# A change to a kernel

A Trainium2 kernel in raw Bass. Each change is traced through the code before it is run; then its result is given, and at the end why.

## The inputs

From the reference program:

~~~python
kernel_name = 'mk_seq_preln_d1_jaxref_r4_16c52b'
_drawn_inputs = setup_inputs
def setup_inputs(seed: int=0):
    np.random.seed(seed)
    _w = jnp.asarray
    def _L0_attn_setup():
        import jax, jax.numpy as jnp
        import numpy as np
        B, N, D = (2, 512, 256)
        H, DH = (16, 64)
        SOFTCLAMP = 50.0
        SCALE = DH ** (-0.5)
        key = jax.random.key(seed)
        ks = jax.random.split(key, 5)
        std = D ** (-0.5)
        return {'x': jax.random.normal(ks[0], (B, N, D), dtype=jnp.float32), 'Wq': jax.random.normal(ks[1], (H * DH, D), dtype=jnp.float32) * std, 'Wk': jax.random.normal(ks[2], (H * DH, D), dtype=jnp.float32) * std, 'Wv': jax.random.normal(ks[3], (H * DH, D), dtype=jnp.float32) * std, 'Wo': jax.random.normal(ks[4], (D, H * DH), dtype=jnp.float32) * std}
    _L0_attn_in = _L0_attn_setup()
    def _L0_ffn_setup():
        import jax, jax.numpy as jnp
        import numpy as np
        D, FF, E, K = (256, 256, 8, 2)
        B, S = (4, 256)
        def _gelu(x):
            return jax.nn.gelu(x, approximate=False)
        key = jax.random.key(seed)
        ks = jax.random.split(key, 12)
        s = 0.02
        return {'x': jax.random.normal(ks[0], (B, S, D), jnp.float32), 'gate_w': jax.random.normal(ks[1], (D, E), jnp.float32) * s, 'gate_b': jnp.zeros((E,), jnp.float32), 'sw1': jax.random.normal(ks[2], (D, FF), jnp.float32) * s, 'sb1': jnp.zeros((FF,), jnp.float32), 'sw2': jax.random.normal(ks[3], (FF, D), jnp.float32) * s, 'sb2': jnp.zeros((D,), jnp.float32), 'w1': jax.random.normal(ks[4], (E, D, FF), jnp.float32) * s, 'b1': jnp.zeros((E, FF), jnp.float32), 'w2': jax.random.normal(ks[5], (E, FF, D), jnp.float32) * s, 'b2': jnp.zeros((E, D), jnp.float32)}
    _L0_ffn_in = _L0_ffn_setup()
    _d = {'L0_attn_x': _L0_attn_in['x'], 'L0_attn_Wq': _L0_attn_in['Wq'], 'L0_attn_Wk': _L0_attn_in['Wk'], 'L0_attn_Wv': _L0_attn_in['Wv'], 'L0_attn_Wo': _L0_attn_in['Wo'], 'L0_ffn_gate_w': _L0_ffn_in['gate_w'], 'L0_ffn_gate_b': _L0_ffn_in['gate_b'], 'L0_ffn_sw1': _L0_ffn_in['sw1'], 'L0_ffn_sb1': _L0_ffn_in['sb1'], 'L0_ffn_sw2': _L0_ffn_in['sw2'], 'L0_ffn_sb2': _L0_ffn_in['sb2'], 'L0_ffn_w1': _L0_ffn_in['w1'], 'L0_ffn_b1': _L0_ffn_in['b1'], 'L0_ffn_w2': _L0_ffn_in['w2'], 'L0_ffn_b2': _L0_ffn_in['b2']}
    _x0 = _d['L0_attn_x']
    _d['L0_attn_x'] = jax.random.normal(jax.random.fold_in(jax.random.key(seed), 1), (16, 512, 256), dtype=_x0.dtype)
    del _x0
    return _d
def setup_inputs(seed=0):
    import zlib
    import numpy as np
    out = dict(_drawn_inputs(seed))
    spreads = {'L0_ffn_gate_b': (0.0, 0.521),
     'L0_ffn_sb1': (0.0, 0.536),
     'L0_ffn_sb2': (0.0, 0.1),
     'L0_ffn_b1': (0.0, 0.8),
     'L0_ffn_b2': (0.0, 0.332)}
    factors = {'L0_ffn_w1': 4.301, 'L0_ffn_w2': 4.011}
    for name, (base, spread) in spreads.items():
        noise = np.random.default_rng([zlib.crc32(name.encode()), seed]).standard_normal(out[name].shape)
        drawn = base * np.exp(spread * noise) if base else spread * noise
        out[name] = jnp.asarray(drawn.astype(out[name].dtype))
    for name, factor in factors.items():
        out[name] = (out[name] * factor).astype(out[name].dtype)
    return out
~~~

## The kernel

This version passes the check below. Parts that the changes do not touch are left out, as marked.

~~~python
from contextlib import ExitStack
import concourse.bass as bass
from concourse import mybir
F32 = mybir.dt.float32
F32R = mybir.dt.float32r
I32 = mybir.dt.int32
ALU = mybir.AluOpType
ACT = mybir.ActivationFunctionType
AX = mybir.AxisListType
P = 128
D = 256
DC = D // P
NSEQ, N = 16, 512
NT = N // P
H, DH = 16, 64
PAIRS = H // 2
HD = H * DH
FF = 256
FC = FF // P
E = 8
NE = E + 1
SOFTCLAMP = 50.0
SCALE = DH ** -0.5
# ... lines 24 to 53 stand in the diff
def block_program(nc, x, wqT, wkT, wvT, woT, gate_w, gate_b_rows, w1s, w1, w2s, w2,
                  b1_cols, b2_twice, sb2_cols, out):
    with ExitStack() as ctx:
        def sb(name, shape, dt=F32, stack=ctx):
            return stack.enter_context(nc.sbuf_tensor(name, shape, dt))
        def ps(name, shape):
# ... lines 60 to 76 stand in the diff
        x_next = sb("x_next", [P, NT, D])
        x_res = sb("x_res", [P, NT, D])
        xnT = [sb(f"xnT{s}", [P, DC, N], F32R) for s in ("h", "l")]
        qkT = [sb(f"qkT{s}", [P, 2, N], F32R) for s in ("h", "l")]
        x2T = qkT
# ... lines 82 to 88 left out
        logit = sb("logit", [P, NT, E])
        row1 = sb("row1", [P, NT, 1])
# ... lines 91 to 95 left out
            prob1 = sb("prob1", [P, 2, N], F32, arena)
# ... lines 97 to 100 left out
        with ExitStack() as arena:
            attnT = sb("attnT", [P, DC, N], F32, arena)
        with ExitStack() as arena:
            hT = [[sb(f"hT{k}{s}", [P, FC, N], F32R, arena) for s in ("h", "l")] for k in range(2)]
# ... lines 105 to 115 stand in the diff
            sb("under_compare", [P, 4 * N], F32, arena)
            greater = sb("greater", [P, NT, E, E], F32, arena)
            equal = sb("equal", [P, NT, E, E], F32, arena)
        def prob(p, u):
            return (prob0[p % 2], prob1, prob2)[u]
        ring = [ps(f"ring{k}", [P, 2, N]) for k in range(2)]
        acc = ps("acc", [P, 2, N])
# ... lines 123 to 131 stand in the diff
        stored = sem("stored")
        ring_full = sem("ring_full")
        act_emptied = sem("act_emptied")
        dve_emptied = sem("dve_emptied")
        turn_hi = sem("turn_hi")
        exp_done = sem("exp_done")
        masked = sem("masked")
        sum_steps = sem("sum_steps")
        den_done = sem("den_done")
        o_steps = sem("o_steps")
# ... lines 142 to 147 stand in the diff
        gate_steps = sem("gate_steps")
        gate_exp = sem("gate_exp")
        turned_gate = sem("turned_gate")
        combine_ready = sem("combine_ready")
        spread = sem("spread")
        h_steps = sem("h_steps")
        y_done = sem("y_done")
        acc_done = sem("acc_done")
# ... lines 156 to 204 stand in the diff
                sp.wait_ge(xnext_loaded, 16)
                sp.wait_ge(out_ready, i + 1)
                sp.dma_start(x_res[:, :, :], x_tiles[i]).then_inc(xres_loaded, 16)
                sp.wait_ge(out_ready, i + 2)
                sp.dma_start(out_tiles[i], x_next[:, :, :]).then_inc(stored, 16)
                stores = sp.to_reg(i * 16 + 16)
                sp.wait_ge(xnext_loaded, 16)
                sp.wait_ge(stored, stores)
        @block.gpsimd
        def _(pool):
# ... lines 215 to 217 left out
            nc.gpsimd.memset(pick_f[:, :, :], 0.0).then_inc(const_ready, 1)
            pool.wait_ge(const_ready, 1)
# ... lines 220 to 223 left out
            nc.gpsimd.affine_select(out=pick_f[:, :, :], in_=pick_f[:, :, :], compare_op=ALU.not_equal,
                                    fill=1.0, base=0, pattern=[[-1, E], [0, P]],
                                    channel_multiplier=1).then_inc(const_ready, 1)
            pool.wait_ge(const_ready, 2)
# ... lines 228 to 233 stand in the diff
                        exps = pool.to_reg(i * 24 + (3 * p + u + 1))
                        pool.wait_ge(const_ready, 3)
                        pool.wait_ge(exp_done, exps)
                        for _, at in SCORE_UNITS[u]:
                            diag = prob(p, u)[:, :, at:at + P]
                            last = nc.gpsimd.affine_select(out=diag, in_=diag, compare_op=ALU.is_ge, fill=0.0,
                                                           base=0, pattern=[[0, 2], [1, P]],
                                                           channel_multiplier=-1)
                        last.then_inc(masked, 1)
# ... lines 243 to 246 left out
                    nc.gpsimd.tensor_tensor(key_sum[:, :, :], t0[:, :, P:N], t13[:, :, 0:N - P],
                                            ALU.add).then_inc(sum_steps, 1)
                    pool.wait_ge(sum_steps, i * 24 + 3 * p + 1)
                    nc.gpsimd.tensor_tensor(key_sum[:, :, P:], key_sum[:, :, P:], t2[:, :, :],
                                            ALU.add).then_inc(sum_steps, 1)
                    pool.wait_ge(sum_steps, i * 24 + 3 * p + 2)
                    nc.gpsimd.tensor_tensor(key_sum[:, :, 2 * P:], key_sum[:, :, 2 * P:], t13[:, :, N - P:],
# ... lines 254 to 272 stand in the diff
                def exponentiate(n):
                    _, p, u = RING[n]
                    cols = prob(p, u)[:, :, :]
                    act.wait_ge(act_emptied, i * ACT_TURN + (ACT_FIRST + emptied(n)[0]))
                    nc.scalar.activation(cols, cols, ACT.Exp, scale=SOFTCLAMP).then_inc(exp_done, 1)
                waiting = None
                for n, (kind, a, b) in enumerate(RING):
# ... lines 280 to 285 stand in the diff
                        if waiting is not None:
                            exponentiate(waiting)
                        waiting = n
                    elif waiting is not None:
                        exponentiate(waiting)
# ... lines 291 to 300 stand in the diff
                        e = a
                        act.wait_ge(ring_full, full(n))
                        if e >= 1:
                            act.wait_ge(h_steps, i * 26 + (3 * e - 1))
                        for c in range(FC):
                            last = nc.scalar.activation(gelu[:, c, :], slot[:, c, :], ACT.Gelu,
                                                        bias=b1c[:, e, c:c + 1])
                        last.then_inc(act_emptied, 1)
                act.wait_ge(acc_done, i * 2 + 1)
                nc.scalar.activation(yT[:, 0, :], acc[:, 0, :], ACT.Identity,
                                     bias=sb2c[:, 0:1]).then_inc(y_copied, 1)
# ... lines 312 to 319 stand in the diff
                    last = nc.vector.bn_stats(stats[:, t, :], src[:, t, :])
                last.then_inc(ln_steps, 1)
                stats_done = dve.to_reg(steps + 1)
                dve.wait_ge(xnext_loaded, 16)
                dve.wait_ge(ln_steps, stats_done)
                for t in range(NT):
                    last = nc.vector.bn_aggr(mean_var[:, t, :], stats[:, t, :])
                last.then_inc(ln_steps, 1)
# ... lines 328 to 332 left out
                nc.vector.tensor_scalar(rstd[:, :, :].bitcast(I32), var_eps[:, :, :].bitcast(I32), -0.5,
                                        RSQRT_GUESS, ALU.mult, ALU.add).then_inc(ln_steps, 1)
                for k in range(NEWTON):
# ... lines 336 to 342 left out
                    nc.vector.scalar_tensor_tensor(rstd[:, :, :], newton[:, :, :], 1.5, rstd[:, :, :],
                                                   ALU.add, ALU.mult).then_inc(ln_steps, 1)
            def layernorm_apply(src, steps):
                dve.wait_ge(ln_steps, steps + LN_STEPS)
                for t in range(NT):
# ... lines 348 to 386 stand in the diff
                    nc.vector.tensor_tensor(norm[:, :], bank_o[:, :], norm[:, :], ALU.mult).then_inc(o_steps, 1)
                    dve.wait_ge(o_steps, i * 32 + (4 * p + 2))
                    if p >= 1:
                        dve.wait_ge(projected, i * PAIRS + p)
                    nc.vector.tensor_copy(oT[0][:, :], norm[:, :]).then_inc(o_steps, 1)
                    dve.wait_ge(o_steps, i * 32 + (4 * p + 3))
                    nc.vector.tensor_tensor(oT[1][:, :], norm[:, :], oT[0][:, :].bitcast(F32),
                                            ALU.subtract).then_inc(o_steps, 1)
# ... lines 395 to 408 stand in the diff
                normalise(PAIRS - 1)
                dve.wait_ge(projected, i * PAIRS + PAIRS)
                nc.vector.tensor_copy(attnT[:, 1, :], acc[:, 1, :]).then_inc(attn_copied, 1)
                dve.wait_ge(turned_attn, i + 1)
                dve.wait_ge(xres_loaded, i * 16 + 16)
                for k, bank in enumerate((bank_o, bank_d)):
                    half = x_res[:, 2 * k:2 * k + 2, :].rearrange("p t d -> p (t d)")
                    last = nc.vector.tensor_tensor(half, half, bank[:, :], ALU.add)
                last.then_inc(x1_ready, 1)
# ... lines 418 to 438 stand in the diff
                then(nc.vector.reciprocal(row1[:, :, :], row1[:, :, :]))
                then(nc.vector.tensor_tensor(prob8[:, :, :], logit[:, :, :],
                                             row1[:, :, :].to_broadcast([P, NT, E]), ALU.mult))
                shape = [P, NT, E, E]
# ... lines 443 to 451 left out
                then(nc.vector.scalar_tensor_tensor(combine[:, :, :], combine[:, :, :], 2.0, prob8[:, :, :],
                                                    ALU.is_lt, ALU.mult))
                then(nc.vector.tensor_copy(combine2[:, :, 0:E], combine[:, :, :]))
# ... lines 455 to 465 stand in the diff
                        nc.vector.tensor_tensor(gelu[:, :, :], gelu[:, :, :],
                                                bank[:, None, :].to_broadcast([P, FC, N]),
# ... lines 468 to 472 left out
                    nc.vector.tensor_copy(hh[:, :, :], gelu[:, :, :]).then_inc(h_steps, 1)
                    dve.wait_ge(h_steps, i * 26 + (3 * e + 1))
# ... lines 475 to 481 stand in the diff
                dve.wait_ge(turned_y, i + 1)
                for k, bank in enumerate((bank_o, bank_d)):
                    half = slice(2 * k, 2 * k + 2)
                    last = nc.vector.tensor_tensor(x_next[:, half, :].rearrange("p t d -> p (t d)"),
                                                   x_res[:, half, :].rearrange("p t d -> p (t d)"),
                                                   bank[:, :], ALU.add)
                last.then_inc(out_ready, 1)
        @block.tensor
        def _(pe):
            def product(dst, w, m, start, stop):
# ... lines 492 to 509 stand in the diff
                        last = product(slot[:, k, :], [a[:, c, t * P:(t + 1) * P] for a in xnT],
                                       [w[:, c, k * N:(k + 1) * N] for w in w_v], c == 0, c == DC - 1)
                last.then_inc(ring_full, 1)
            pe.wait_ge(const_ready, 3)
            pe.wait_ge(xn_ready, 1)
            turn_tokens(ring[0], x_next)
            pe.wait_ge(lo_split, 1)
            pe.wait_ge(dve_emptied, 1)
            for t in range(NT):
                if t >= 2:
                    pe.wait_ge(act_emptied, t - 1)
                project_v(ring[(t + 1) % 2], t)
# ... lines 522 to 528 stand in the diff
                    return i * ACT_TURN + (ACT_FIRST + k)
                def dves(k):
                    return i * DVE_TURN + (DVE_FIRST + k)
                turn = [0]
                def slot_for(*unit):
                    n = turn[0]
                    assert RING[n] == unit
                    turn[0] += 1
                    if n == 0:
                        pe.wait_ge(act_emptied, acts(0))
                    elif n == 1:
                        pe.wait_ge(dve_emptied, dves(0))
                    elif RING[n - 2][0] in EMPTIED_BY_ACT:
                        pe.wait_ge(act_emptied, acts(emptied(n - 2)[0]))
                    else:
                        pe.wait_ge(dve_emptied, dves(emptied(n - 2)[1]))
                    return ring[n % 2]
                def scores(p, u):
                    slot = slot_for("scores", p, u)
                    if u == 0:
                        n = RING.index(("qk", p, 0)) if p else -1
                        pe.wait_ge(dve_emptied, dves(emptied(n)[1] if p else 0))
                    for j, at in SCORE_UNITS[u]:
                        q = slice(j * P, N)
                        for n, (a, b) in enumerate(((0, 0), (0, 1), (1, 0))):
                            for h in range(2):
                                r = slice(h * DH, (h + 1) * DH)
                                last = pe.matmul(slot[:, h, at:at + N - j * P],
                                                 qkT[a][r, 1, j * P:(j + 1) * P], qkT[b][r, 0, q],
                                                 start=(n == 0), stop=(n == 2))
                    last.then_inc(ring_full, 1)
                def values(p):
                    if p == 0:
                        pe.wait_ge(out_ready, i + 1)
                    else:
                        pe.wait_ge(o_steps, i * 32 + (4 * p - 2))
                    units = [(u, j, at) for u in range(3) for j, at in SCORE_UNITS[u]]
                    for k, (u, j, at) in enumerate(units):
                        pe.wait_ge(masked, i * 24 + (3 * p + u + 1))
                        for h in range(2):
                            f = p * P + h * DH
                            pe.matmul(bank_o[h * DH:(h + 1) * DH, j * P:N], v[:, j, f:f + DH],
                                      prob(p, u)[:, h, at:at + N - j * P],
                                      start=(k == 0), stop=(k == len(units) - 1))
                def denominators(p):
                    pe.wait_ge(sum_steps, i * 24 + (3 * p + 3))
                    for h in range(2):
                        pe.matmul(bank_d[h * DH:(h + 1) * DH, 0:P], ones[:, :],
                                  prob(p, 0)[:, h, 0:P], start=True, stop=True)
                    for h in range(2):
                        last = pe.matmul(bank_d[h * DH:(h + 1) * DH, P:N], ones[:, :], key_sum[:, h, :],
                                         start=True, stop=True)
                    last.then_inc(den_done, 1)
                def project_out(p):
                    pe.wait_ge(o_steps, i * 32 + (4 * p + 4))
                    for c in range(DC):
                        last = product(acc[:, c, :], [w[:, p, c * P:(c + 1) * P] for w in w_o],
                                       [a[:, :] for a in oT], p == 0, p == PAIRS - 1)
                    last.then_inc(projected, 1)
                def turn_back(src, done):
                    for t in range(NT):
                        bank = (bank_o, bank_d)[t // 2]
                        for c in range(DC):
                            at = (t % 2) * D + c * P
                            last = pe.transpose(bank[:, at:at + P], src[:, c, t * P:(t + 1) * P], ident[:, :])
# ... lines 594 to 636 stand in the diff
                    for f in range(FC):
                        for c in range(DC):
                            last = product(slot[:, f, :], [w[:, e, c, f * P:(f + 1) * P] for w in w_1],
                                           [a[:, c, :] for a in x2T], c == 0, c == DC - 1)
                    last.then_inc(ring_full, 1)
# ... lines 642 to 647 left out
                def expert_out(e):
                    pe.wait_ge(h_steps, i * 26 + (3 * e + 2))
                    for c in range(DC):
                        for f in range(FC):
                            last = product(acc[:, c, :], [w[:, e, f, c * P:(c + 1) * P] for w in w_2],
                                           [a[:, f, :] for a in hT[e % 2]], e == 0 and f == 0,
                                           e == NE - 1 and f == FC - 1)
                        if e == NE - 1:
                            last.then_inc(acc_done, 1)
# ... lines 657 to 672 stand in the diff
                                  stop=False)
                for e in range(1, NE):
                    if e + 2 < NE:
# ... lines 676 to 682 stand in the diff
                turn_back(yT, turned_y)
                assert turn[0] == len(RING)
_OUT = "out_dram"
def kernel(L0_attn_x, L0_attn_Wq, L0_attn_Wk, L0_attn_Wv, L0_attn_Wo, L0_ffn_gate_w, L0_ffn_gate_b,
# ... lines 687 to 690 left out
    def laid(a):
        return np.ascontiguousarray(a)
    b1 = np.concatenate([np.asarray(L0_ffn_sb1)[None], np.asarray(L0_ffn_b1)])
    arrays = {
        "x": laid(L0_attn_x),
        "wqT": laid(np.asarray(L0_attn_Wq).T),
        "wkT": laid(np.asarray(L0_attn_Wk).T),
# ... lines 698 to 704 stand in the diff
        "w2": laid(L0_ffn_w2),
        "b1_cols": laid(b1.reshape(NE, FC, P).transpose(2, 0, 1)),
# ... lines 707 to 716 left out
~~~

## The check

Each version is built for the chip and then run in the instruction-level simulator with its race detector on. The run must end, and the outputs must be finite and agree with the reference within bounds. A version can fail by a data race, a semaphore race, a deadlock, NaN or inf, wrong values, a read of memory that it has not written, or a refusal by the build. The simulator fills memory that was never written with NaN and refuses most reads of bytes that still belong to an earlier tile.

## Change 1, to the kernel above

~~~diff
--- before.py
+++ after.py
@@ -24,30 +24,34 @@
 EPS = 1e-5
 RSQRT_GUESS = float(0x5F3759DF)
 NEWTON = 3
-STAGES = 2
 LN_STEPS = 4 + 3 * NEWTON
 SCORE_UNITS = [[(0, 0)], [(1, 0), (3, N - P)], [(2, 0)]]
 UNIT_COLS = [N, N, N // 2]
 def ring_plan():
     units = []
     for p in range(PAIRS):
-        units += [("scores", p, u) for u in range(3)]
         if p + 1 < PAIRS:
-            units.append(("qk", p + 1, 0))
+            units += [("scores", p, 0), ("scores", p, 1), ("scores", p, 2), ("qk", p + 1, 0)]
         else:
-            units.append(("turn1", 0, 0))
+            units += [("scores", p, 0), ("turn1", 0, 0), ("scores", p, 1), ("scores", p, 2)]
     units += [("v", t, 0) for t in range(NT)]
     units += [("turn2", 0, 0), ("gate", 0, 0)]
     units += [("hidden", e, 0) for e in range(NE)]
     units += [("qk", 0, 0)]
     return units
 RING = ring_plan()
+TURN2 = RING.index(("turn2", 0, 0))
 EMPTIED_BY_ACT = ("scores", "v", "hidden")
 ACT_FIRST, DVE_FIRST = NT, 2
 RING_FIRST = ACT_FIRST + DVE_FIRST
 ACT_TURN = sum(k[0] in EMPTIED_BY_ACT for k in RING)
 DVE_TURN = len(RING) - ACT_TURN
 assert len(RING) % 2 == 0 and RING_FIRST % 2 == 0
+HI_PARTS = {"turn1": 1, "qk": 2}
+HI_FIRST = sum(HI_PARTS.values())
+HI_TURN = sum(HI_PARTS.get(k[0], 0) for k in RING)
+def hi_parts(n):
+    return sum(HI_PARTS.get(k[0], 0) for k in RING[:n])
 def emptied(n):
     by_act = sum(k[0] in EMPTIED_BY_ACT for k in RING[:n + 1])
     return by_act, n + 1 - by_act
@@ -60,17 +64,25 @@
             return ctx.enter_context(nc.psum_tensor(name, shape, F32))
         def sem(name):
             return ctx.enter_context(nc.semaphore(name))
-        w_qk = [sb(f"w_qk{s}", [P, 2, DC, HD], F32R) for s in ("h", "l")]
-        w_v = [sb(f"w_v{s}", [P, DC, HD], F32R) for s in ("h", "l")]
-        w_o = [sb(f"w_o{s}", [P, PAIRS, D], F32R) for s in ("h", "l")]
-        w_1 = [sb(f"w_1{s}", [P, NE, DC, FF], F32R) for s in ("h", "l")]
-        w_2 = [sb(f"w_2{s}", [P, NE, FC, D], F32R) for s in ("h", "l")]
-        w_g = [sb(f"w_g{s}", [P, DC, E], F32R) for s in ("h", "l")]
+        GATE = DC * E
+        sizes = {"w_qk": 2 * DC * HD, "w_v": DC * HD, "w_o": PAIRS * D, "w_1": GATE + NE * DC * FF,
+                 "w_2": NE * FC * D}
+        split = {name: [sb(f"{name}h", [P, n], F32R)] for name, n in sizes.items()}
+        with ExitStack() as loads:
+            raw = {name: sb(f"{name}_raw", [P, n], F32, loads) for name, n in sizes.items()}
+        for name, n in sizes.items():
+            split[name].append(sb(f"{name}l", [P, n], F32R))
+        w_qk = [w[:, :].rearrange("p (m c f) -> p m c f", m=2, c=DC) for w in split["w_qk"]]
+        w_v = [w[:, :].rearrange("p (c f) -> p c f", c=DC) for w in split["w_v"]]
+        w_o = [w[:, :].rearrange("p (k d) -> p k d", k=PAIRS) for w in split["w_o"]]
+        w_g = [w[:, 0:GATE + P] for w in split["w_1"]]
+        w_1 = [w[:, GATE:].rearrange("p (e c f) -> p e c f", e=NE, c=DC) for w in split["w_1"]]
+        w_2 = [w[:, :].rearrange("p (e c d) -> p e c d", e=NE, c=FC) for w in split["w_2"]]
         b_2 = [sb(f"b_2{s}", [2 * E, D], F32R) for s in ("h", "l")]
         pick = sb("pick", [2 * E, E, P], F32R)
         b1c = sb("b1c", [P, NE, FC])
         sb2c = sb("sb2c", [P, DC])
-        gate_b = sb("gate_b", [P, E])
+        gate_b = sb("gate_b", [E, 1])
         ident = sb("ident", [P, P])
         ones = sb("ones", [P, DH])
         lower = sb("lower", [P, E, E])
@@ -105,11 +117,12 @@
             gelu = sb("gelu", [P, FC, N], F32, arena)
             combineT = sb("combineT", [2 * E, N], F32R, arena)
         with ExitStack() as arena:
+            sb("under_gateT", [P, 5 * FC * N], F32, arena)
+            gateT = sb("gateT", [E, N], F32, arena)
+        with ExitStack() as arena:
             sb("under_yT", [P, 4 * N], F32, arena)
             yT = sb("yT", [P, DC, N], F32, arena)
         with ExitStack() as arena:
-            stage = [sb(f"stage{k}", [P, 2048], F32, arena) for k in range(STAGES)]
-            small = sb("small", [P, DC * E], F32, arena)
             small2 = sb("small2", [2 * E, D], F32, arena)
             pick_f = sb("pick_f", [2 * E, E, P], F32, arena)
         with ExitStack() as arena:
@@ -123,9 +136,10 @@
         bank_o = ps("bank_o", [P, N])
         bank_d = ps("bank_d", [P, N])
         small_loaded = sem("small_loaded")
-        stage_loaded = [sem(f"stage_loaded{k}") for k in range(STAGES)]
         hi_split = sem("hi_split")
         lo_split = sem("lo_split")
+        expert_hi = sem("expert_hi")
+        expert_lo = sem("expert_lo")
         const_ready = sem("const_ready")
         xnext_loaded = sem("xnext_loaded")
         xres_loaded = sem("xres_loaded")
@@ -142,6 +156,10 @@
         projected = sem("projected")
         attn_copied = sem("attn_copied")
         turned_attn = sem("turned_attn")
+        turned2 = sem("turned2")
+        x2_hi = sem("x2_hi")
+        k_projected = sem("k_projected")
+        turned_logits = sem("turned_logits")
         x1_ready = sem("x1_ready")
         ln_steps = sem("ln_steps")
         xn_ready = sem("xn_ready")
@@ -156,49 +174,40 @@
         y_copied = sem("y_copied")
         turned_y = sem("turned_y")
         out_ready = sem("out_ready")
-        pieces = [
-            ([(wvT.rearrange("(c p) f -> p c f", p=P), 0, 2048)], [w[:, :] for w in w_v], (DC, HD)),
-            ([(wqT.rearrange("(c p) f -> p c f", p=P), 0, 2048)], [w[:, 0] for w in w_qk], (DC, HD)),
-            ([(wkT.rearrange("(c p) f -> p c f", p=P), 0, 2048)], [w[:, 1] for w in w_qk], (DC, HD)),
-            ([(woT.rearrange("(k p) d -> p k d", p=P), 0, 2048)], [w[:, :] for w in w_o], (PAIRS, D)),
+        def rows(a):
+            return a.rearrange("(c p) f -> p c f", p=P)
+        def cols(name, a, b, src):
+            return raw[name][:, a:b].rearrange("p (a b) -> p a b", b=src.shape[2]), src
+        one = DC * FF
+        loads = [
+            cols("w_v", 0, DC * HD, rows(wvT)),
+            cols("w_qk", 0, DC * HD, rows(wqT)),
+            cols("w_qk", DC * HD, 2 * DC * HD, rows(wkT)),
+            cols("w_o", 0, PAIRS * D, rows(woT)),
+            cols("w_1", 0, GATE, rows(gate_w)),
+            cols("w_1", GATE, GATE + one, rows(w1s)),
+            cols("w_1", GATE + one, GATE + NE * one, w1.rearrange("e (c p) f -> p (e c) f", p=P)),
+            cols("w_2", 0, one, rows(w2s)),
+            cols("w_2", one, NE * one, w2.rearrange("e (c p) f -> p (e c) f", p=P)),
         ]
-        for shared, routed, dst in ((w1s, w1, w_1), (w2s, w2, w_2)):
-            one = DC * FF
-            pieces.append((
-                [(shared.rearrange("(c p) f -> p c f", p=P), 0, one),
-                 (routed[0:2].rearrange("e (c p) f -> p (e c) f", p=P), one, 3 * one)],
-                [w[:, 0:3].rearrange("p e c f -> p (e c) f") for w in dst], (3 * DC, FF)))
-            for e0 in (2, 5):
-                pieces.append((
-                    [(routed[e0:e0 + 3].rearrange("e (c p) f -> p (e c) f", p=P), 0, 3 * one)],
-                    [w[:, e0 + 1:e0 + 4].rearrange("p e c f -> p (e c) f") for w in dst], (3 * DC, FF)))
-        NPIECES = len(pieces)
-        NPARTS = [0] * STAGES
-        piece_loaded = []
-        for k, (srcs, _, _) in enumerate(pieces):
-            NPARTS[k % STAGES] += len(srcs)
-            piece_loaded.append(16 * NPARTS[k % STAGES])
-        def staged(k):
-            (a, b) = pieces[k][2]
-            return stage[k % STAGES][:, 0:a * b].rearrange("p (a b) -> p a b", a=a)
+        loaded = [sem(f"loaded{k}") for k in range(len(loads))]
+        attention_parts = [("w_v", 0, DC * HD, 0), ("w_qk", 0, DC * HD, 1),
+                           ("w_qk", DC * HD, 2 * DC * HD, 2), ("w_o", 0, PAIRS * D, 3)]
+        expert_parts = [("w_1", 0, GATE + one, 5), ("w_1", GATE + one, GATE + NE * one, 6),
+                        ("w_2", 0, one, 7), ("w_2", one, NE * one, 8)]
         x_tiles = x.rearrange("s (t p) d -> s p t d", p=P)
         out_tiles = out.rearrange("s (t p) d -> s p t d", p=P)
         block = ctx.enter_context(nc.Block())
         @block.sync
         def _(sp):
             sp.dma_start(x_next[:, :, :], x_tiles[0]).then_inc(xnext_loaded, 16)
-            for k, (srcs, _, _) in enumerate(pieces):
+            for k, (dst, src) in enumerate(loads):
+                sp.dma_start(dst, src).then_inc(loaded[k], 16)
                 if k == 3:
-                    sp.dma_start(small[:, :], gate_w.rearrange("(c p) e -> p c e", p=P)).then_inc(small_loaded, 16)
                     sp.dma_start(small2[:, :], b2_twice).then_inc(small_loaded, 16)
                     sp.dma_start(b1c[:, :, :], b1_cols).then_inc(small_loaded, 16)
                     sp.dma_start(sb2c[:, :], sb2_cols).then_inc(small_loaded, 16)
                     sp.dma_start(gate_b[:, :], gate_b_rows).then_inc(small_loaded, 16)
-                if k >= STAGES:
-                    sp.wait_ge(lo_split, k - STAGES + 1)
-                for src, a, b in srcs:
-                    dst = stage[k % STAGES][:, a:b].rearrange("p (a b) -> p a b", b=src.shape[2])
-                    sp.dma_start(dst, src).then_inc(stage_loaded[k % STAGES], 16)
             sp.wait_ge(ring_full, 1)
             with sp.Fori(0, NSEQ) as i:
                 sp.dma_start(x_next[:, :, :], x_tiles[(i + 1) % NSEQ]).then_inc(xnext_loaded, 16)
@@ -228,6 +237,15 @@
             nc.gpsimd.affine_select(out=pick_f[:, :, :], in_=pick_f[:, :, :], compare_op=ALU.not_equal,
                                     fill=1.0, base=-E, pattern=[[-1, E], [0, P]],
                                     channel_multiplier=1).then_inc(const_ready, 1)
+            for k, (name, a, b, load) in enumerate(expert_parts):
+                if load == 5:
+                    pool.wait_ge(loaded[4], 16)
+                pool.wait_ge(loaded[load], 16)
+                nc.gpsimd.tensor_copy(split[name][0][:, a:b], raw[name][:, a:b]).then_inc(expert_hi, 1)
+                pool.wait_ge(expert_hi, k + 1)
+                nc.gpsimd.tensor_tensor(split[name][1][:, a:b], raw[name][:, a:b],
+                                        split[name][0][:, a:b].bitcast(F32),
+                                        ALU.subtract).then_inc(expert_lo, 1)
             with pool.Fori(0, NSEQ) as i:
                 for p in range(PAIRS):
                     for u in range(3):
@@ -254,19 +272,16 @@
                                             ALU.add).then_inc(sum_steps, 1)
         @block.scalar
         def _(act):
-            def split_hi(k):
-                act.wait_ge(stage_loaded[k % STAGES], piece_loaded[k])
-                nc.scalar.copy(pieces[k][1][0], staged(k)).then_inc(hi_split, 1)
-            for k in range(3):
-                split_hi(k)
+            for name, a, b, load in attention_parts:
+                act.wait_ge(loaded[load], 16)
+                nc.scalar.copy(split[name][0][:, a:b], raw[name][:, a:b]).then_inc(hi_split, 1)
             def copy_v(slot, t, full):
                 act.wait_ge(ring_full, full)
                 nc.scalar.copy(v[:, t, :], slot[:, :, :].rearrange("p a n -> p (a n)")).then_inc(act_emptied, 1)
-            for k in range(3, NPIECES):
-                split_hi(k)
             for t in range(NT):
                 copy_v(ring[(t + 1) % 2], t, t + 2)
-            act.wait_ge(lo_split, NPIECES)
+            act.wait_ge(small_loaded, 16 * 4)
+            act.wait_ge(gate_steps, 2)
             with act.Fori(0, NSEQ) as i:
                 def full(n):
                     return i * len(RING) + (RING_FIRST + n + 1)
@@ -280,6 +295,8 @@
                     slot = ring[n % 2]
                     if kind == "scores":
                         p, u = a, b
+                        if u == 1 and p >= 1:
+                            act.wait_ge(sum_steps, i * 24 + 3 * p)
                         act.wait_ge(ring_full, full(n))
                         nc.scalar.activation(prob(p, u)[:, :, :], slot[:, :, 0:UNIT_COLS[u]],
                                              ACT.Tanh, scale=SCALE / SOFTCLAMP).then_inc(act_emptied, 1)
@@ -291,10 +308,16 @@
                         waiting = None
                     if kind == "v":
                         copy_v(slot, a, full(n))
-                        if a == 1:
+                        if a == 0:
                             act.wait_ge(projected, i * PAIRS + PAIRS)
                             nc.scalar.copy(attnT[:, 0, :], acc[:, 0, :]).then_inc(attn_copied, 1)
                         if a == NT - 1:
+                            for c in range(DC):
+                                if c == 0:
+                                    act.wait_ge(turned2, i + 1)
+                                else:
+                                    act.wait_ge(ring_full, full(TURN2))
+                                nc.scalar.copy(x2T[0][:, c, :], ring[TURN2 % 2][:, c, :]).then_inc(x2_hi, 1)
                             act.wait_ge(gate_steps, i * 12 + 4)
                             nc.scalar.activation(logit[:, :, :], logit[:, :, :], ACT.Exp).then_inc(gate_exp, 1)
                     if kind == "hidden":
@@ -312,8 +335,10 @@
         @block.vector
         def _(dve):
             def split_lo(k):
+                name, a, b, _ = attention_parts[k]
                 dve.wait_ge(hi_split, k + 1)
-                nc.vector.tensor_tensor(pieces[k][1][1], staged(k), pieces[k][1][0].bitcast(F32),
+                nc.vector.tensor_tensor(split[name][1][:, a:b], raw[name][:, a:b],
+                                        split[name][0][:, a:b].bitcast(F32),
                                         ALU.subtract).then_inc(lo_split, 1)
             def layernorm_stats(src, steps):
                 for t in range(NT):
@@ -348,39 +373,42 @@
                     last = nc.vector.tensor_scalar(x_next[:, t, :], src[:, t, :], mean_var[:, t, 0:1],
                                                    rstd[:, t, :], ALU.subtract, ALU.mult)
                 last.then_inc(xn_ready, 1)
-            def empty_split(dst, slot, full, his):
+            def split_hi_lo(dst, src, his):
+                nc.vector.tensor_copy(dst[0], src).then_inc(turn_hi, 1)
+                dve.wait_ge(turn_hi, his)
+                return nc.vector.tensor_tensor(dst[1], src, dst[0].bitcast(F32), ALU.subtract)
+            def empty_turned(slot, full, his):
                 dve.wait_ge(ring_full, full)
-                nc.vector.tensor_copy(dst[0][:, :, :], slot[:, :, :]).then_inc(turn_hi, 1)
-                dve.wait_ge(turn_hi, his)
-                nc.vector.tensor_tensor(dst[1][:, :, :], slot[:, :, :], dst[0][:, :, :].bitcast(F32),
-                                        ALU.subtract).then_inc(dve_emptied, 1)
+                split_hi_lo([a[:, :, :] for a in xnT], slot[:, :, :], his + 1).then_inc(dve_emptied, 1)
+            def empty_qk(slot, full, his, ks):
+                dve.wait_ge(k_projected, ks)
+                split_hi_lo([a[:, 1, :] for a in qkT], slot[:, 1, :], his + 1)
+                dve.wait_ge(ring_full, full)
+                split_hi_lo([a[:, 0, :] for a in qkT], slot[:, 0, :], his + 2).then_inc(dve_emptied, 1)
             dve.wait_ge(xnext_loaded, 16)
             layernorm_stats(x_next, 0)
             layernorm_apply(x_next, 0)
             split_lo(0)
             dve.wait_ge(const_ready, 3)
             nc.vector.tensor_copy(pick[:, :, :], pick_f[:, :, :]).then_inc(out_ready, 1)
-            empty_split(xnT, ring[0], 1, 1)
-            split_lo(1)
-            split_lo(2)
-            dve.wait_ge(small_loaded, 16 * 5)
-            g3 = small[:, :].rearrange("p (c e) -> p c e", c=DC)
-            nc.vector.tensor_copy(w_g[0][:, :, :], g3)
+            empty_turned(ring[0], 1, 0)
+            for k in range(1, len(attention_parts)):
+                split_lo(k)
+            dve.wait_ge(small_loaded, 16 * 4)
             nc.vector.tensor_copy(b_2[0][:, :], small2[:, :]).then_inc(gate_steps, 1)
             dve.wait_ge(gate_steps, 1)
-            nc.vector.tensor_tensor(w_g[1][:, :, :], g3, w_g[0][:, :, :].bitcast(F32), ALU.subtract)
             nc.vector.tensor_tensor(b_2[1][:, :], small2[:, :], b_2[0][:, :].bitcast(F32),
                                     ALU.subtract).then_inc(gate_steps, 1)
             dve.wait_ge(gate_steps, 2)
-            for k in range(3, NPIECES):
-                split_lo(k)
-            empty_split(qkT, ring[1], RING_FIRST, 2)
+            empty_qk(ring[1], RING_FIRST, 1, 1)
             with dve.Fori(0, NSEQ) as i:
                 def full(n):
                     return i * len(RING) + (RING_FIRST + n + 1)
                 def his(n):
-                    return i * (DVE_TURN - 1) + (DVE_FIRST + emptied(n)[1] - (n > RING.index(("gate", 0, 0))))
+                    return i * HI_TURN + (HI_FIRST + hi_parts(n))
                 def normalise(p):
+                    if p >= 1:
+                        dve.wait_ge(o_steps, i * 32 + 4 * p)
                     dve.wait_ge(den_done, i * 8 + (p + 1))
                     nc.vector.reciprocal(norm[:, :], bank_d[:, :]).then_inc(o_steps, 1)
                     dve.wait_ge(o_steps, i * 32 + (4 * p + 1))
@@ -395,14 +423,14 @@
                 for p in range(PAIRS):
                     if p == 6:
                         layernorm_apply(x_next, i * (2 * LN_STEPS) + LN_STEPS)
+                    if p + 1 == PAIRS:
+                        n = RING.index(("turn1", 0, 0))
+                        empty_turned(ring[n % 2], full(n), his(n))
                     if p >= 1:
                         normalise(p - 1)
                     if p + 1 < PAIRS:
                         n = RING.index(("qk", p + 1, 0))
-                        empty_split(qkT, ring[n % 2], full(n), his(n))
-                    else:
-                        n = RING.index(("turn1", 0, 0))
-                        empty_split(xnT, ring[n % 2], full(n), his(n))
+                        empty_qk(ring[n % 2], full(n), his(n), i * PAIRS + (p + 2))
                     if p == 5:
                         dve.wait_ge(xnext_loaded, i * 16 + 32)
                         layernorm_stats(x_next, i * (2 * LN_STEPS) + LN_STEPS)
@@ -418,21 +446,24 @@
                 dve.wait_ge(x1_ready, i + 1)
                 layernorm_stats(x_res, i * (2 * LN_STEPS) + 2 * LN_STEPS)
                 layernorm_apply(x_res, i * (2 * LN_STEPS) + 2 * LN_STEPS)
-                n = RING.index(("turn2", 0, 0))
-                empty_split(x2T, ring[n % 2], full(n), his(n))
+                for c in range(DC):
+                    dve.wait_ge(x2_hi, i * DC + (c + 1))
+                    last = nc.vector.tensor_tensor(x2T[1][:, c, :], ring[TURN2 % 2][:, c, :],
+                                                   x2T[0][:, c, :].bitcast(F32), ALU.subtract)
+                last.then_inc(dve_emptied, 1)
                 n = RING.index(("gate", 0, 0))
-                gates = ring[n % 2][:, 0, 0:NT * E].rearrange("p (t e) -> p t e", t=NT)
+                dve.wait_ge(ring_full, full(n))
+                nc.vector.tensor_scalar(gateT[:, :], ring[n % 2][0:E, 0, :], gate_b[:, :], None,
+                                        ALU.add).then_inc(dve_emptied, 1)
+                gates = bank_d[:, 0:NT * E].rearrange("p (t e) -> p t e", t=NT)
                 step = [0]
                 def then(ins):
                     step[0] += 1
                     ins.then_inc(gate_steps, 1)
                     dve.wait_ge(gate_steps, i * 12 + (2 + step[0]))
-                dve.wait_ge(ring_full, full(n))
-                nc.vector.tensor_tensor(logit[:, :, :], gates, gate_b[:, None, :].to_broadcast([P, NT, E]),
-                                        ALU.add).then_inc(dve_emptied, 1)
-                dve.wait_ge(dve_emptied, i * DVE_TURN + (DVE_FIRST + emptied(n)[1]))
-                then(nc.vector.tensor_reduce(row1[:, :, :], logit[:, :, :], AX.X, ALU.max))
-                then(nc.vector.tensor_tensor(logit[:, :, :], logit[:, :, :],
+                dve.wait_ge(turned_logits, i + 1)
+                then(nc.vector.tensor_reduce(row1[:, :, :], gates, AX.X, ALU.max))
+                then(nc.vector.tensor_tensor(logit[:, :, :], gates,
                                              row1[:, :, :].to_broadcast([P, NT, E]), ALU.subtract))
                 dve.wait_ge(gate_exp, i + 1)
                 then(nc.vector.tensor_reduce(row1[:, :, :], logit[:, :, :], AX.X, ALU.add))
@@ -455,11 +486,12 @@
                 then(nc.vector.tensor_tensor(combine2[:, :, E:], combine[:, :, :],
                                              combine2[:, :, 0:E].bitcast(F32), ALU.subtract))
                 assert step[0] == 12
-                dve.wait_ge(turned_gate, i + 1)
-                nc.vector.tensor_copy(combineT[:, :], bank_d[0:2 * E, :]).then_inc(combine_ready, 1)
                 for e in range(NE):
                     n = RING.index(("hidden", e, 0))
                     dve.wait_ge(act_emptied, i * ACT_TURN + (ACT_FIRST + emptied(n)[0]))
+                    if e == 1:
+                        dve.wait_ge(turned_gate, i + 1)
+                        nc.vector.tensor_copy(combineT[:, :], bank_d[0:2 * E, :]).then_inc(combine_ready, 1)
                     if e >= 1:
                         bank = bank_o if e % 2 else bank_d
                         dve.wait_ge(spread, i * 8 + e)
@@ -475,7 +507,7 @@
                     nc.vector.tensor_tensor(hl[:, :, :], gelu[:, :, :], hh[:, :, :].bitcast(F32),
                                             ALU.subtract).then_inc(h_steps, 1)
                 n = RING.index(("qk", 0, 0))
-                empty_split(qkT, ring[n % 2], full(n), his(n))
+                empty_qk(ring[n % 2], full(n), his(n), i * PAIRS + (PAIRS + 1))
                 dve.wait_ge(acc_done, i * 2 + 2)
                 nc.vector.tensor_scalar(yT[:, 1, :], acc[:, 1, :], sb2c[:, 1:2], None,
                                         ALU.add).then_inc(y_copied, 1)
@@ -492,18 +524,20 @@
                 pe.matmul(dst, w[0], m[0], start=start, stop=False)
                 pe.matmul(dst, w[0], m[1], start=False, stop=False)
                 return pe.matmul(dst, w[1], m[0], start=False, stop=stop)
-            def turn_tokens(slot, src):
+            def turn_tokens(slot, src, first=None):
                 for c in range(DC):
                     for t in range(NT):
                         last = pe.transpose(slot[:, c, t * P:(t + 1) * P], src[:, t, c * P:(c + 1) * P],
                                             ident[:, :])
+                    if first is not None and c == 0:
+                        last.then_inc(first, 1)
                 last.then_inc(ring_full, 1)
             def project_qk(slot, p):
-                for m in range(2):
+                for m in (1, 0):
                     for c in range(DC):
                         last = product(slot[:, m, :], [w[:, m, c, p * P:(p + 1) * P] for w in w_qk],
                                        [a[:, c, :] for a in xnT], c == 0, c == DC - 1)
-                last.then_inc(ring_full, 1)
+                    last.then_inc(k_projected if m else ring_full, 1)
             def project_v(slot, t):
                 for k in range(2):
                     for c in range(DC):
@@ -522,7 +556,7 @@
             pe.wait_ge(lo_split, 3)
             pe.wait_ge(act_emptied, NT - 1)
             project_qk(ring[1], 0)
-            pe.wait_ge(lo_split, NPIECES)
+            pe.wait_ge(lo_split, len(attention_parts))
             pe.wait_ge(gate_steps, 2)
             with pe.Fori(0, NSEQ) as i:
                 def acts(k):
@@ -594,43 +628,44 @@
                     last.then_inc(done, 1)
                 for p in range(PAIRS):
                     scores(p, 0)
+                    if p + 1 == PAIRS:
+                        slot = slot_for("turn1", 0, 0)
+                        pe.wait_ge(xn_ready, i * 2 + 2)
+                        turn_tokens(slot, x_next)
+                    scores(p, 1)
                     if p >= 1:
                         denominators(p - 1)
-                    scores(p, 1)
                     if 2 <= p < PAIRS - 1:
                         project_out(p - 2)
                     scores(p, 2)
                     if p + 1 < PAIRS:
                         project_qk(slot_for("qk", p + 1, 0), p + 1)
                     else:
-                        slot = slot_for("turn1", 0, 0)
-                        pe.wait_ge(xn_ready, i * 2 + 2)
-                        turn_tokens(slot, x_next)
                         project_out(p - 2)
                     values(p)
                 last_pair = PAIRS - 1
+                denominators(last_pair)
                 slot = slot_for("v", 0, 0)
                 n = RING.index(("turn1", 0, 0))
                 pe.wait_ge(dve_emptied, dves(emptied(n)[1]))
                 project_v(slot, 0)
-                denominators(last_pair)
                 project_out(last_pair - 1)
+                project_out(last_pair)
                 project_v(slot_for("v", 1, 0), 1)
-                project_out(last_pair)
-                project_v(slot_for("v", 2, 0), 2)
                 pe.wait_ge(attn_copied, i * 2 + 2)
                 turn_back(attnT, turned_attn)
+                project_v(slot_for("v", 2, 0), 2)
                 project_v(slot_for("v", 3, 0), 3)
                 slot = slot_for("turn2", 0, 0)
                 pe.wait_ge(xn_ready, i * 2 + 3)
-                turn_tokens(slot, x_next)
+                turn_tokens(slot, x_next, turned2)
                 slot = slot_for("gate", 0, 0)
+                pe.wait_ge(expert_lo, len(expert_parts))
                 n = RING.index(("turn2", 0, 0))
                 pe.wait_ge(dve_emptied, dves(emptied(n)[1]))
-                for t in range(NT):
-                    for c in range(DC):
-                        last = product(slot[:, 0, t * E:(t + 1) * E], [a[:, c, t * P:(t + 1) * P] for a in x2T],
-                                       [w[:, c, :] for w in w_g], c == 0, c == DC - 1)
+                for c in range(DC):
+                    last = product(slot[:, 0, :], [w[:, c * E:c * E + P] for w in w_g],
+                                   [a[:, c, :] for a in x2T], c == 0, c == DC - 1)
                 last.then_inc(ring_full, 1)
                 def hidden(e):
                     slot = slot_for("hidden", e, 0)
@@ -657,16 +692,24 @@
                     if e < NE - 1:
                         last.then_inc(y_done, 1)
                 hidden(0)
+                n = RING.index(("gate", 0, 0))
+                copied = pe.to_reg(dves(emptied(n)[1]))
+                pe.wait_ge(const_ready, 3)
+                pe.wait_ge(dve_emptied, copied)
+                for t in range(NT):
+                    last = pe.transpose(bank_d[:, t * E:(t + 1) * E], gateT[:, t * P:(t + 1) * P],
+                                        ident[0:E, 0:E])
+                last.then_inc(turned_logits, 1)
                 hidden(1)
+                hidden(2)
                 pe.wait_ge(gate_steps, i * 12 + (2 + 12))
                 for t in range(NT):
                     last = pe.transpose(bank_d[0:2 * E, t * P:(t + 1) * P], combine2[:, t, :].bitcast(F32),
                                         ident[:, :])
                 last.then_inc(turned_gate, 1)
-                hidden(2)
+                expert_out(0)
                 pe.wait_ge(combine_ready, i + 1)
                 spread_weight(1)
-                expert_out(0)
                 for c in range(DC):
                     for w in b_2:
                         pe.matmul(acc[:, c, :], w[:, c * P:(c + 1) * P], combineT[:, :], start=False,
@@ -676,7 +719,7 @@
                         hidden(e + 2)
                     if e + 1 < NE:
                         spread_weight(e + 1)
-                    if e == NE - 1:
+                    if e == NE - 2:
                         project_qk(slot_for("qk", 0, 0), 0)
                     expert_out(e)
                 pe.wait_ge(y_copied, i * 2 + 2)
@@ -698,7 +741,7 @@
         "wvT": laid(np.asarray(L0_attn_Wv).T),
         "woT": laid(np.asarray(L0_attn_Wo).T),
         "gate_w": laid(L0_ffn_gate_w),
-        "gate_b_rows": laid(np.broadcast_to(np.asarray(L0_ffn_gate_b), (P, E))),
+        "gate_b_rows": laid(np.asarray(L0_ffn_gate_b).reshape(E, 1)),
         "w1s": laid(L0_ffn_sw1),
         "w1": laid(L0_ffn_w1),
         "w2s": laid(L0_ffn_sw2),
~~~

### Trace

1. Hunks in order.
 - Ring plan: `turn1` moves between scores(7,0) and scores(7,1). `TURN2`, `HI_PARTS`, `HI_FIRST`, `HI_TURN` are new.
 - Weights: five flat hi tensors, `raw` copies in a closed stack, then the lows. `w_g` becomes a view of w_1, and `gate_b` becomes [E,1].
 - Arena: `gateT` added, stage buffers and `small` gone.
 - Semaphores: `loaded[k]`, `expert_hi/lo`, `turned2`, `x2_hi`, `k_projected`, `turned_logits` added.
 - SP: loads without waits. Pool: splits the expert weights. ACT: splits attention weights, waits on `sum_steps`, copies x2 hi.
 - DVE: `empty_turned`, `empty_qk`, an o_steps wait, gate through `gateT`, combineT copy moved to e==1.
 - PE: k before q, new orders for turn1, denominators, project_out, turn_back, gate, experts, last qk.

2. Space and aliasing. The sizes are 16384+8192+8192+18496+18432 = 69696 bytes for hi. The raw set is equal and is popped, and the lows then take the same bytes in the same order. Each low therefore lies exactly on its own raw. `tensor_tensor(low, raw, hi, subtract)` works in place at equal addresses, and the Trainium skill gives `tensor_tensor` no 2-port mode, so the split-half overlap hazard does not arise. Weights hold the same bytes as before, and the arena top stays: `gateT` ends at 22528, where hT+gelu+combineT end, so nothing grows.

3. Who writes each weight before its first read? `loaded[k]` is one semaphore per DMA, waited at 16. ACT writes four hi parts; DVE `split_lo(k)` waits `hi_split` k+1. PE waits lo_split 1 for v, 3 for qk, 4 before the loop. Pool part 0 covers columns 0..528 of w_1, waiting `loaded[4]` and `loaded[5]`; parts 1 to 3 cover the rest. Pool waits `expert_hi` k+1 between its two instructions, and PE waits `expert_lo` 4 before gate. SP waits on nobody there, so this drains.

4. The gate lhsT is `w[:, c*E:c*E + P]`. For c=1 it is columns 8..136, inside the 144-wide view and inside written w_1. Output rows 8..127 are finite rubbish, and DVE reads only `[0:E, 0, :]`. The bias [8,1] matches partitions 0..7, and `small_loaded` now totals 64 with the wait at `16 * 4`. The transposes [8,128] to [128,8] use `ident[0:E, 0:E]` and land at t*E+e, the layout `gates` expects.

5. Does `gateT` clash? It starts at 5*4096 = 20480, where combineT lies (16384 of hT plus 4096 of gelu). DVE writes gateT, PE reads it, `turned_logits` goes to DVE, and combineT is written only later at e==1. The prior sequence's combineT reads precede this gate matmul on PE, whose `ring_full` DVE awaits. Lines 97-100 are left out, but whatever attention buffers lie there have been consumed before turn2.

6. Ring counts. Units 0..27 are p=0..6; 28 scores, 29 turn1, 30 and 31 scores, 32..35 v, 36 turn2, 37 gate, 38..46 hidden, 47 qk. ACT_TURN is 24+4+9 = 37 and DVE_TURN 11. The PE call order matches: hidden(8) at e=6, qk at e=7. The initial dve_emptied is 2 and act_emptied 4, as the constants say. turn_hi begins at 1+2 = 3, and one turn adds 8*2+1 = 17. turn1 waits 3+14+1 = 18, the eighteenth copy. `k_projected` is 1 at the start, p+2 in turn 0, 9 at its end, +8 per turn.

7. Could `empty_qk` overwrite K while scores read it? `k_projected` rides on a matmul issued after scores(p,2), and the skill's TensorE page has matmuls complete in program order. DVE reads bank `slot[:, 1]` while PE writes bank `slot[:, 0]`, so no bank is shared. At the end x2T is the same memory; hidden(8) precedes that qk.

8. denominators(p-1) now follows scores(p,1), so prob1 could be overwritten under Pool's sum. `act.wait_ge(sum_steps, i * 24 + 3 * p)` before the Tanh closes that. Pool's sum of p-1 needs the exps of p-1, which ACT ran by the qk unit, and the `den_done` of denominators(p-2), which PE issues before scores(p,1), so there is no cycle.

9. Pair 7. PE: scores(7,0), turn1, scores(7,1), denominators(6), scores(7,2), project_out(5), values(7). DVE empties turn1 first, which releases unit 31, then normalise(6) waits projected 6, given by project_out(5). xn_ready 2 came at p=6. ACT at unit 29 runs the pending Exp. The xnT overwrite follows project_qk(7). No cycle.

10. Tail. denominators(7), v0, project_out(6), project_out(7), v1, turn_back, v2, v3. ACT after v0 waits projected 8, which needs normalise(7), which needs denominators(7); PE issues denominators(7) before v0 and project_out(7) before it waits `attn_copied`. attnT lies on 0..4096, prob0[0], last read for p=6. v is overwritten only after values(7), by PE order.

11. turn2. ACT copies c=0 after `turned2` while PE writes c=1: separate banks. DVE subtracts c after `x2_hi` i*2+c+1, when ACT has moved on to the other bank. Unit 38 waits dve_emptied, which covers both readers. qkT's last scores are older on PE.

12. Experts. hidden(0), logits transposes, hidden(1), hidden(2). hidden(2) needs the gelu of 0, which follows Exp, which needs gate_steps +4, which needs `turned_logits`, already issued. DVE finishes 12 steps and h_steps 2; e=1 waits hidden(1) and `turned_gate`, which PE gives without needing e=1. expert_out(0) needs only h_steps 2, and acc is free since `attn_copied` i*2+2. bank_d passes from logits to combine through gate_steps 14, then to spread(2) after combine_ready. Lines 642-647 are left out; spread(8) still precedes the qk, as its DVE reader needs.

13. Startup reuse of the arena by prob: ACT waits `gate_steps` 2, and DVE issues its reads of pick_f and small2 in order before that. b1c is covered by small_loaded.

14. Weighing: every count agrees and no cycle or shared bank appears. The riskiest access is the Tanh into prob1 while Pool may still be summing, closed by `act.wait_ge(sum_steps, i * 24 + 3 * p)`. What remains open is Pool's fp32r writes and the unseen lines. The forecast is that the version passes.

Verdict before the run: it passes the check (chance of passing: 83 in 100).

### Result

The version passed the check.

## Why change 1 passed

A near version failed with a data race:

~~~text
RaceCondition: Single-core race (core 0)
WRITE(prob1) without proper synchronization with prior op READ(prob1) which is Pool instruction #28, but this WRITE is only synchronized with Pool instructions through #25.
Prior Instruction I-163 :  PL TensorTensor wait:S[sum_steps]>=R[Pool_tmp_147] out=[dt.float32@key_sum_set+256:[[768, 128], [384, 2], [1, 128]]] in=[dt.float32@key_sum_set+256:[[768, 128], [384, 2], [1, 128]], dt.float32@prob1_set+384:[[1024, 128], [512, 2], [1, 128]]] op=AluOpType.add  update:S[sum_steps]++1
[cut]
~~~

From that version to this one:

~~~diff
--- before.py
+++ after.py
@@ -296,4 +296,6 @@
                     if kind == "scores":
                         p, u = a, b
+                        if u == 1 and p >= 1:
+                            act.wait_ge(sum_steps, i * 24 + 3 * p)
                         act.wait_ge(ring_full, full(n))
                         nc.scalar.activation(prob(p, u)[:, :, :], slot[:, :, 0:UNIT_COLS[u]],
@@ -406,4 +408,6 @@
                     return i * HI_TURN + (HI_FIRST + hi_parts(n))
                 def normalise(p):
+                    if p >= 1:
+                        dve.wait_ge(o_steps, i * 32 + 4 * p)
                     dve.wait_ge(den_done, i * 8 + (p + 1))
                     nc.vector.reciprocal(norm[:, :], bank_d[:, :]).then_inc(o_steps, 1)
@@ -690,5 +694,7 @@
                 hidden(0)
                 n = RING.index(("gate", 0, 0))
-                pe.wait_ge(dve_emptied, dves(emptied(n)[1]))
+                copied = pe.to_reg(dves(emptied(n)[1]))
+                pe.wait_ge(const_ready, 3)
+                pe.wait_ge(dve_emptied, copied)
                 for t in range(NT):
                     last = pe.transpose(bank_d[:, t * E:(t + 1) * E], gateT[:, t * P:(t + 1) * P],
~~~

The weakest place is `prob1`, a single buffer reused by every pair. The change issues `denominators(p - 1)` after `scores(p, 1)`. Earlier it came first, so its wait on `sum_steps` at `i * 24 + (3 * p + 3)`, called with p-1, ran on PE before the `ring_full` that ACT awaits. That ordered Pool's last sum ahead of the Tanh into `prob1`. After the move, `ring_full` for `scores(p, 1)` no longer carries it.

The near version lacks three waits: this direct one, the `o_steps` wait in `normalise` and PE's `const_ready` wait. Only the first stands before a write of `prob1`. Its message names a WRITE of `prob1` against Pool's READ at `prob1_set+384`, added into `key_sum_set+256`. That is the third sum, which reads `t13[:, :, N - P:]`. The writer is not printed; it is likely that Tanh.

`act.wait_ge(sum_steps, i * 24 + 3 * p)` restores the order. Pool makes three increments per pair and 24 per sequence, so p=1 waits for 3 and p=7 for 21, the end of pair p-1. No cycle arises, since pair p-1's Exps ran by the `qk` unit and PE issues `denominators(p - 2)`, whose `den_done` Pool's sums also await, before `scores(p, 1)`. For p=0, the previous sequence's `denominators(7)` already waited on PE.

The rule comes from the message: a write must be synchronised with the earlier reads of the same bytes by other engines.

On a chip. No chip run of this version is shown, and a pass in the simulator leaves that open.

The trace in hindsight. The forecast was right. Step 8 decided it: it found that the moved `denominators` uncovers `prob1` and that the `sum_steps` wait closes it, which is the wait whose absence the near run's message reports. Recounted: 69696 bytes of hi weights, 37 ACT and 11 DVE units, 17 `turn_hi` per turn, `turn1` waiting for 18, `k_projected` at 9.

Step 2's arena top and step 10's place of `attnT` on `prob0[0]` rest on left-out lines; steps 5 and 12 also touch some. Step 14's doubt about Pool's fp32r writes is settled for build and simulator only. The added `o_steps` wait is only listed in step 1, and PE's added `const_ready` wait is in no step; the printed message does not show what they prevent.

To carry over. When a PE instruction that waits on another engine is moved later in the queue, check which other engines got their ordering through it, and whether a direct wait with the right count per trip now guards each reused buffer.
